# A change to a kernel

A Trainium2 kernel in raw Bass. Each change is traced through the code before it is run; then its result is given, and at the end why.

## The inputs

The reference program's inputs, by name, type and shape:

~~~text
x: float32 [50000, 128]
src: int32 [25000]
dst: int32 [25000]
edge_type_9: int32 [25000]
edge_weight1: float32 [25000, 1]
L0_gnn_W: float32 [128, 256]
L1_gnn_bn0_gamma: float32 [128]
L1_gnn_bn0_beta: float32 [128]
L1_gnn_W1: float32 [128, 128]
L1_gnn_b1: float32 [128]
L1_gnn_bn1_gamma: float32 [128]
L1_gnn_bn1_beta: float32 [128]
L1_gnn_W2: float32 [128, 128]
L1_gnn_b2: float32 [128]
L1_gnn_bn2_gamma: float32 [128]
L1_gnn_bn2_beta: float32 [128]
L2_gnn_W: float32 [128, 128]
L2_gnn_b: float32 [128]
L3_gnn_W_msg: float32 [128, 128]
L3_gnn_b_msg: float32 [128]
L3_gnn_edge_embed: float32 [9, 128]
L3_gnn_W_ih: float32 [384, 128]
L3_gnn_W_hh: float32 [384, 128]
L3_gnn_b_ih: float32 [384]
L3_gnn_b_hh: float32 [384]
~~~

## The kernel

This version passes the check below. Parts that the changes do not touch are left out, as marked.

~~~python
import numpy as np
import concourse.bass as bass
from concourse import mybir
N_NODES, N_EDGES, F = 50000, 25000, 128
P = 128
STEPS = 49
NT = 8
ET = 4
NODE_TILES, EDGE_TILES = STEPS * NT, STEPS * ET
NPAD, EPAD = NODE_TILES * P, EDGE_TILES * P
W1C = F + 4
NTYPES = 9
# ... lines 13 to 19 stand in the diff
class Stage:
    def __init__(self, nc, name, per):
        self.sem = nc.alloc_semaphore(name)
        self.per = per
    def before(self, phase):
        return sum(STEPS * self.per.get(p, 0) for p in PHASES[:PHASES.index(phase)])
    def at(self, phase, step, k=None):
        per = self.per[phase]
        return step * per + (self.before(phase) + (per if k is None else k))
    def end(self, phase):
        return self.before(phase) + STEPS * self.per.get(phase, 0)
class Slots:
    def __init__(self, nc, name, per, n):
        own = [nc.alloc_semaphore(f"{name}{s}") for s in range(n)]
        self.sems = own * (4 // n)
# ... lines 35 to 37 left out
    def at(self, phase, q, s, back=0):
        q, s = q + (s - back) // 4 if (s - back) // 4 else q, (s - back) % 4
        per = 16 * self.per[phase]
        return q * (per * (4 // self.n)) + (self.before(phase, s) + per * (s // self.n + 1))
    def end(self, phase, s):
        return self.before(phase, s) + 16 * self.per.get(phase, 0) * len(range(s % self.n, STEPS, self.n))
def steps(eng, *stages):
    longest = max(lag for lag, _ in stages)
    first = (4 + longest + 3) // 4
    def turn(t):
        for lag, body in stages:
            if 0 <= t - lag < STEPS:
                body(t - lag, (t - lag) // 4, (t - lag) % 4)
    for t in range(4 * first):
        turn(t)
    with eng.Fori(first, STEPS // 4) as group:
        for i in range(4):
            for lag, body in stages:
                back = (i - lag) // 4
                body(group * 4 + (i - lag), group + back if back else group, (i - lag) % 4)
    for t in range(STEPS - 1, STEPS + longest):
        turn(t)
def early(step, n):
    return isinstance(step, int) and step < n
def build(nc, x, gidx_d, dst_d, nxt_d, typ_d, wgt_d, dstrow_d, WaT, WbT, W1, W2, WL2T, WmT, WihT, WhhT,
# ... lines 63 to 66 left out
    add, sub, mul, mx, eq = ALU.add, ALU.subtract, ALU.mult, ALU.max, ALU.is_equal
    def sb(name, shape, dt=f32):
        return nc.alloc_sbuf_tensor(name, shape, dt)
# ... lines 70 to 80 left out
    iota_lo, iota_hi = sb("iota_lo", [P, P]), sb("iota_hi", [P, NODE_TILES])
# ... lines 82 to 84 left out
    emb_sb, bmsg_sb = sb("emb_sb", [NTYPES, F]), sb("bmsg_sb", [NTYPES, F])
# ... lines 86 to 93 left out
    hi_f, lo_f = sb("hi_f", [P, EDGE_TILES]), sb("lo_f", [P, EDGE_TILES])
# ... lines 95 to 97 left out
    drow = [sb(f"drow{s}", [P, 1 + ET * P], i32) for s in range(4)]
# ... lines 99 to 108 left out
    def four(name, shape, n, dt=f32):
        return [sb(f"{name}{s}", shape, dt) for s in range(n)] * (4 // n)
    xin = four("xin", [P, NT, F], 4)
    din = four("din", [P, NT, F], 4)
    ncol = four("ncol", [P, 5, NT], 4)
    nst, nmv = sb("nst", [P, NT, 6]), sb("nmv", [P, NT, 2])
    nstd, nrs, nbias = sb("nstd", [P, NT]), four("nrs", [P, NT], 2), four("nbias", [P, NT], 2)
    zb = four("z", [P, NT, F], 4)
    zT = four("zT", [P, NT * F], 2)
    yout = four("yout", [P, NT, W1C], 4)
    hbuf = four("hbuf", [P, NT, F + 1], 2)
    aT = four("aT", [P, NT * F], 2)
    rn = [sb(f"rn{g}", [P, 4 * P]) for g in range(2)]
    hmn = [sb(f"hmn{g}", [P, 4 * P]) for g in range(2)]
    upd = four("upd", [P, 2, 4 * P], 2)
    grow, srow = four("grow", [P, ET], 4, u32), four("srow", [P, ET], 2, u32)
    msg = [b[:, 0:ET, :] for b in zb]
    sel = [b[:, ET:2 * ET, :] for b in zb]
    msgw = [b[:, 0:ET, :] for b in yout]
# ... lines 128 to 142 stand in the diff
    tp_ps, y_ps, gram_ps = bank[0:2], bank[2:4], bank[7]
    deg_ps = bank[6]
    zT_ps, aT_ps, back_ps = bank[0], bank[2], [bank[3], bank[1]]
    r_ps, hn_ps, in_ps, u_ps = bank[4:8]
    D = DENSE
    loaded = Slots(nc, "loaded", {p: 1 for p in ["E0"] + D}, 4)
    agg_in = Slots(nc, "agg_in", {p: 1 for p in D}, 4)
    stored = Slots(nc, "stored", {p: 1 for p in D}, 4)
    gathered = Slots(nc, "gathered", {p: ET for p in EDGE}, 4)
    scattered = Slots(nc, "scattered", {p: ET for p in EDGE}, 2)
    drow_in = Slots(nc, "drow_in", {p: 1 for p in EDGE}, 4)
    idx_ok, srow_ok = (Stage(nc, n, {p: 1 for p in EDGE}) for n in ("idx_ok", "srow_ok"))
    cols_ok = Stage(nc, "cols_ok", {p: 3 for p in EDGE})
    estats = Stage(nc, "estats", {p: ET for p in LN_EDGE})
    emoments = Stage(nc, "emoments", {p: ET for p in LN_EDGE})
    ers_ok = Stage(nc, "ers_ok", {p: 1 for p in LN_EDGE})
    eww_ok = Stage(nc, "eww_ok", {p: 1 for p in EDGE})
    centred = Stage(nc, "centred", {p: ET for p in LN_EDGE})
    scaled = Stage(nc, "scaled", {"E1": ET, "E2": 1, "E4": ET})
# ... lines 162 to 177 stand in the diff
               "A3": ((MEAN, mean), (RSTD, rstd), (AGG, sqd), (SELF, dinv2)),
               "A5": ((AGG, sqd), (SELF, dinv2)), "A6": ((RSTD, rstd), (BIAS, mbias)),
               "A7": (), "A8": ((RSTD, rstd), (BIAS, mbias))}
    ncols_ok = Stage(nc, "ncols_ok", {p: len(COLUMNS[p]) for p in D})
    z_ok = Stage(nc, "z_ok", {p: NT for p in ("A1", "A3", "A6", "A8")})
    agg_ok = Stage(nc, "agg_ok", {"A1": NT, "A3": NT, "A5": NT, "A6": 2, "A7": 1})
    tp_done = Stage(nc, "tp_done", {"A1": 2, "A3": 2, "A5": 2, "A8": 4})
    zT_raw = Stage(nc, "zT_raw", {"A3": 2})
    zT_ok = Stage(nc, "zT_ok", {"A1": 2, "A3": 2, "A5": 2, "A8": 4})
    y_done = Stage(nc, "y_done", {"A1": 2, "A3": 2, "A5": 2, "A8": NT})
    y_raw = Stage(nc, "y_raw", {"A3": NT, "A5": NT, "A6": 2})
    y_ok = Stage(nc, "y_ok", {"A1": 2, "A3": 1, "A5": 1, "A6": 1, "A7": 1, "A8": 2})
    gelu_ok = Stage(nc, "gelu_ok", {"A7": 1})
# ... lines 191 to 193 left out
    nstd_ok = Stage(nc, "nstd_ok", {"A1": 1})
    nrs_ok = Stage(nc, "nrs_ok", {"A1": 1})
    nbias_ok = Stage(nc, "nbias_ok", {"A1": 1})
    h_ok = Stage(nc, "h_ok", {"A1": NT})
    gram_done = Stage(nc, "gram_done", {"A1": 1, "A3": 1, "A5": 1})
    gate_ok = Stage(nc, "gate_ok", {"A8": 4})
    hn_ok = Stage(nc, "hn_ok", {"A8": 2})
    nin_ok = Stage(nc, "nin_ok", {"A8": 2})
    tanh_ok = Stage(nc, "tanh_ok", {"A8": 2})
    hmn_ok = Stage(nc, "hmn_ok", {"A8": 2})
    zhn_ok = Stage(nc, "zhn_ok", {"A8": 2})
    nzh_ok = Stage(nc, "nzh_ok", {"A8": 2})
    back_done = Stage(nc, "back_done", {"A8": 2})
# ... lines 207 to 214 stand in the diff
    READY = 1
    W_DMAS, E_DMAS = 8 + 2 + 1 + 3, 6
    MOM_OF = {"E0": 0, "A6": 1, "A7": 2}
    WEIGHT_LAG = {"E0": 3, "E1": 3, "E2": 3, "E3": 4, "E4": 4}
    COEF_OF = {"A1": 0, "A3": 1, "A5": 2}
    SRC = {"E0": x, "E1": x1_d, "E2": t1_d, "E3": x2_d, "E4": x3_d}
    XIN = {"A1": x, "A3": x1_d, "A5": t1_d, "A6": x1_d, "A7": x2_d, "A8": x3_d}
    DIN = {"A1": agg_d, "A3": agg_d, "A5": agg_d, "A6": t2_d, "A7": agg_d, "A8": agg_d}
    OUT = {"A1": x1_d, "A3": t1_d, "A5": t2_d, "A6": x2_d, "A7": x3_d, "A8": out}
    EW = {"E0": wb, "E1": w1, "E2": w2, "E3": wl2}
    NW = {"A1": wa, "A3": w1, "A5": w2}
    def held(eng, semaphore, value):
# ... lines 227 to 233 stand in the diff
        for s in range(landed.n):
            held(eng, landed.sems[s], landed.end(last, s))
        if last in COEF_OF:
            held(eng, coef_ready, COEF_OF[last] + 1)
    with nc.Block() as block:
        @block.sync
        def _(sp):
            for a, b in ((gidx, gidx_d), (dst_i, dst_d), (nxt_i, nxt_d), (typ_i, typ_d), (wgt, wgt_d)):
                sp.dma_start(a[:], b).then_inc(edges_in, 16)
            sp.dma_start(vec[:], vecs).then_inc(edges_in, 16)
            for a, b in ((wa, WaT), (wb, WbT), (w1, W1), (w2, W2), (wl2, WL2T), (wm, WmT), (wih, WihT), (whh, WhhT)):
                sp.dma_start(a[:], b).then_inc(weights_in, 16)
            sp.dma_start(emb_sb[:], emb).then_inc(weights_in, 16)
            sp.dma_start(bmsg_sb[:], rows[3:4, :].to_broadcast([NTYPES, F])).then_inc(weights_in, 16)
            sp.dma_start(gb[:], gate_biases).then_inc(weights_in, 16)
            for i in range(3):
                sp.dma_start(row[:, i, :], rows[i:i + 1, :].to_broadcast([P, F])).then_inc(weights_in, 16)
            def transfers(ph):
# ... lines 252 to 254 left out
                def load(c, q, s):
                    if not early(c, 4):
                        if ph == "E0":
                            held(sp, nstats.sem, nstats.at(ph, c - 4))
                        else:
                            held(sp, y_ok.sem, y_ok.at(ph, c - 4))
                    sp.dma_start(xin[s][:], src[c]).then_inc(loaded.sems[s], 16)
                    if ph != "E0":
# ... lines 263 to 268 stand in the diff
                def store(c, q, s):
                    held(sp, y_ok.sem, y_ok.at(ph, c))
                    width = W1C if ph == "A1" else F
                    sp.dma_start(ov[c], yout[s][:, :, 0:width]).then_inc(stored.sems[s], 16)
                if ph == "E0":
                    steps(sp, (0, destinations), (1, load))
                elif ph in EDGE:
                    steps(sp, (0, destinations))
                elif ph == "A8":
# ... lines 278 to 284 stand in the diff
                sp.wait_ge(stored.sems[s], stored.end("A8", s))
        @block.gpsimd
        def _(pool):
            nc.gpsimd.memset(ident[:], 0.0).then_inc(consts, 1)
            nc.gpsimd.memset(ones[:], 1.0).then_inc(consts, 1)
            nc.gpsimd.iota(iota_lo[:], [[1, P]], base=0, channel_multiplier=0,
                           allow_small_or_imprecise_dtypes=True).then_inc(consts, 1)
            nc.gpsimd.iota(iota_hi[:], [[1, NODE_TILES]], base=0, channel_multiplier=0,
# ... lines 293 to 299 left out
            def edge(ph):
                table = SRC[ph]
                def gather(c, q, s):
                    if not early(c, 4):
                        held(pool, gathered.sems[s], gathered.at(ph, q, s, 4))
                        held(pool, seg_done.sem, seg_done.at(ph, c - 4))
                    nc.gpsimd.tensor_copy(grow[s][:], gidx[:, bass.ds(c * ET, ET)]).then_inc(idx_ok.sem, 1)
                    held(pool, idx_ok.sem, idx_ok.at(ph, c))
                    for k in range(ET):
                        to = msgw[s][:, k, :] if ph == "E1" else msg[s][:, k, :]
                        pool.indirect_dma_start(
                            out=to, out_offset=None, in_=table,
                            in_offset=bass.IndirectOffsetOnAxis(ap=grow[s][:, k:k + 1], axis=0),
                        ).then_inc(gathered.sems[s], 16)
                def scatter(c, q, s):
                    if not early(c, 2):
                        held(pool, scattered.sems[s], scattered.at(ph, q, s, 2))
                    nc.gpsimd.tensor_copy(srow[s][:], scat[:, bass.ds(c * ET, ET)]).then_inc(srow_ok.sem, 1)
                    held(pool, srow_ok.sem, srow_ok.at(ph, c))
                    held(pool, res_ok.sem, res_ok.at(ph, c))
                    for k in range(ET):
                        src = res[s][:, k, :]
                        pool.indirect_dma_start(
                            out=agg_d, out_offset=bass.IndirectOffsetOnAxis(ap=srow[s][:, k:k + 1], axis=0),
# ... lines 324 to 332 stand in the diff
                elif ph == "A6":
                    def body(c, q, s):
                        held(pool, agg_in.sems[s], agg_in.at("A6", q, s))
                        nc.gpsimd.tensor_tensor(din[s][:], din[s][:], a_row[2][:, None, :].to_broadcast([P, NT, F]),
                                                mul).then_inc(agg_ok.sem, 1)
                        held(pool, agg_ok.sem, agg_ok.at("A6", c, 1))
                        nc.gpsimd.tensor_tensor(din[s][:], din[s][:], c_row[2][:, None, :].to_broadcast([P, NT, F]),
                                                add).then_inc(agg_ok.sem, 1)
                    steps(pool, (0, body))
        @block.scalar
        def _(act):
# ... lines 344 to 350 left out
            def edge(ph):
                def std(c, q, s):
                    act.wait_ge(emoments.sem, emoments.at(ph, c))
                    root(estd[:], emv[:, :, 1]).then_inc(estd_ok.sem, 1)
                def middle(c, q, s):
                    if ph == "E3":
                        act.wait_ge(seg_ok.sem, seg_ok.at(ph, c))
                        if not early(c, 2):
                            act.wait_ge(out_done.sem, out_done.at(ph, c - 2))
                        nc.scalar.activation(act_in[s], segT[s], ACT.Gelu_apprx_tanh).then_inc(act_ok.sem, 1)
# ... lines 361 to 380 stand in the diff
                    act.wait_ge(agg_in.sems[s], agg_in.at(ph, q, s))
                    act.wait_ge(ncols_ok.sem, ncols_ok.at(ph, c))
                    for k in range(NT):
                        nc.scalar.mul(din[s][:, k, :], din[s][:, k, :], ncol[s][:, 2, k:k + 1]).then_inc(agg_ok.sem, 1)
                def rows(c, q, s, tiles=range(NT)):
                    act.wait_ge(loaded.sems[s], loaded.at(ph, q, s))
                    act.wait_ge(ncols_ok.sem, ncols_ok.at(ph, c))
                    if not early(c, 4):
                        last = tp_done if ph == "A8" else y_ok
                        act.wait_ge(last.sem, last.at(ph, c - 4))
# ... lines 391 to 393 left out
                def transposed(c, q, s):
                    if not early(c, 2):
                        act.wait_ge(y_done.sem, y_done.at(ph, c - 2))
                    for g in range(2):
                        cols = slice(g * 4 * F, (g + 1) * 4 * F)
# ... lines 399 to 402 left out
                        else:
                            ready_to = zT_raw if ph == "A3" else zT_ok
                            nc.scalar.activation(zT[s][:, cols], tp_ps[g][:], ACT.Relu).then_inc(ready_to.sem, 1)
                    if ph == "A3":
                        for g in range(2):
                            cols = slice(g * 4 * F, (g + 1) * 4 * F)
# ... lines 409 to 416 left out
                def std(c, q, s):
# ... lines 418 to 426 left out
                def gates(c, q, s, g):
# ... lines 428 to 430 left out
                    nc.scalar.activation(rn[g][:], r_ps[:], ACT.Sigmoid, bias=gb[:, 0:1]).then_inc(gate_ok.sem, 1)
# ... lines 432 to 435 left out
                def new(c, q, s, g):
                    act.wait_ge(nin_ok.sem, nin_ok.at(ph, c, g + 1))
                    nc.scalar.activation(rn[g][:], rn[g][:], ACT.Tanh, bias=gb[:, 2:3]).then_inc(tanh_ok.sem, 1)
                def turned(c, q, s, g):
# ... lines 440 to 442 left out
                    cols = slice(g * 4 * P, (g + 1) * 4 * P)
                    act.wait_ge(tp_done.sem, tp_done.at(ph, c, 2 * g + 1))
                    nc.scalar.copy(zT[s][:, cols], zT_ps[:]).then_inc(zT_ok.sem, 1)
                    act.wait_ge(tp_done.sem, tp_done.at(ph, c, 2 * g + 2))
                    nc.scalar.copy(aT[s][:, cols], aT_ps[:]).then_inc(zT_ok.sem, 1)
# ... lines 448 to 451 left out
                if ph == "A1":
                    steps(act, (4, std), (1, scale), (2, transposed), (4, norm))
                elif ph in ("A3", "A5"):
                    steps(act, (1, scale), (2, transposed))
                elif ph == "A6":
                    steps(act, (1, rows))
                elif ph == "A7":
                    steps(act, (1, gelu))
                else:
# ... lines 461 to 467 stand in the diff
                    if ph == "E0":
                        act.wait_ge(degs, 2)
                        nc.scalar.activation(sqd[:], sqd[:], ACT.Sqrt).then_inc(degs, 1)
                else:
# ... lines 472 to 480 left out
        def _(pe):
            pe.wait_ge(consts, 7)
            pe.wait_ge(weights_in, 16 * W_DMAS)
            def edge(ph):
                def message(c, q, s):
                    pe.wait_ge(act_ok.sem, act_ok.at(ph, c))
# ... lines 487 to 493 stand in the diff
                    if ph in ("E1", "E2"):
                        pe.wait_ge(msg_ok.sem, msg_ok.at(ph, c))
                    elif ph == "E4":
                        pe.wait_ge(scaled.sem, scaled.at(ph, c))
                        pe.wait_ge(onehot_ok.sem, onehot_ok.at(ph, c))
                        if not start:
                            pe.wait_ge(act_ok.sem, act_ok.at(ph, c - 1))
                    else:
                        pe.wait_ge(centred.sem, centred.at(ph, c))
                    if not early(c, 2):
                        if ph == "E4":
                            pe.wait_ge(act_ok.sem, act_ok.at(ph, c - 2))
                        else:
                            pe.wait_ge(seg_ok.sem, seg_ok.at(ph, c - 2))
                    if ph == "E4":
                        for k in range(ET):
                            nc.tensor.matmul(cnt_ps[0:NTYPES, k * P:(k + 1) * P], onehot[s][:, k, :], sel[s][:, k, :],
                                             start=True, stop=True)
                    for k in range(ET):
# ... lines 513 to 524 stand in the diff
                    else:
                        pe.wait_ge(seg_ok.sem, seg_ok.at(ph, c))
                    if not early(c, 2):
                        pe.wait_ge(res_ok.sem, res_ok.at(ph, c - 2))
                    src = (act_in if ph == "E3" else segT)[s]
                    for k in range(ET):
                        o, i = out_ps[s][:, k * F:(k + 1) * F], src[:, k * P:(k + 1) * P]
                        last = nc.tensor.transpose(o, i, ident[:]) if ph == "E4" else \
                            nc.tensor.matmul(o, i, EW[ph][:], start=True, stop=True)
                    last.then_inc(out_done.sem, 1)
                if ph == "E4":
                    steps(pe, (3, message), (4, weight), (1, sums))
                else:
                    steps(pe, (WEIGHT_LAG[ph], weight), (1, sums))
            def dense(ph):
                def transposes(c, q, s):
                    for g in range(2):
                        if ph == "A5":
                            pe.wait_ge(loaded.sems[s], loaded.at(ph, q, s))
                        else:
                            pe.wait_ge(z_ok.sem, z_ok.at(ph, c, 4 * g + 4))
                        if not early(c, 1):
                            pe.wait_ge((zT_raw if ph == "A3" else zT_ok).sem,
                                       (zT_raw if ph == "A3" else zT_ok).at(ph, c - 1, g + 1))
                        for k in range(4 * g, 4 * g + 4):
                            src = xin[s] if ph == "A5" else zb[s]
                            last = nc.tensor.transpose(tp_ps[g][:, k % 4 * P:(k % 4 + 1) * P], src[:, k, :], ident[:])
                        last.then_inc(tp_done.sem, 1)
                def products(c, q, s):
                    for g in range(2):
# ... lines 555 to 561 left out
                        for k in range(4 * g, 4 * g + 4):
                            o = y_ps[g][:, k % 4 * F:(k % 4 + 1) * F]
                            nc.tensor.matmul(o, zT[s][:, k * P:(k + 1) * P], NW[ph][:], start=True, stop=False)
                            last = nc.tensor.matmul(o, ident[:], din[s][:, k, :], start=False, stop=True)
                        last.then_inc(y_done.sem, 1)
                def turn(c, q, s, g):
                    for i, (ps, rows) in enumerate(((zT_ps, zb[s]), (aT_ps, din[s]))):
                        if i == 0:
                            pe.wait_ge(z_ok.sem, z_ok.at(ph, c, 4 * g + 4))
                        else:
                            pe.wait_ge(agg_in.sems[s], agg_in.at(ph, q, s))
# ... lines 573 to 576 left out
                        for k in range(4):
                            last = nc.tensor.transpose(ps[:, k * P:(k + 1) * P], rows[:, 4 * g + k, :], ident[:])
                        last.then_inc(tp_done.sem, 1)
                def gate_products(c, q, s, g):
                    pe.wait_ge(zT_ok.sem, zT_ok.at(ph, c, 2 * g + 2))
                    h, a = (b[s][:, g * 4 * P:(g + 1) * 4 * P] for b in (zT, aT))
                    for ps, parts, reader, k in (
# ... lines 584 to 590 left out
                        for j, (w, x_, i) in enumerate(parts):
                            last = nc.tensor.matmul(ps[:], w[:, i * F:(i + 1) * F], x_, start=j == 0,
                                                    stop=j == len(parts) - 1)
                        last.then_inc(y_done.sem, 1)
                def back(c, q, s, g):
# ... lines 596 to 598 left out
                    for k in range(4):
                        last = nc.tensor.transpose(back_ps[g][:, k * F:(k + 1) * F], upd[s][:, g, k * P:(k + 1) * P],
                                                   ident[:])
                    last.then_inc(back_done.sem, 1)
                def half(body, g):
                    return lambda c, q, s: body(c, q, s, g)
                def gram(c, q, s):
                    if ph == "A1":
# ... lines 607 to 609 left out
                    r = hbuf[s] if ph == "A1" else yout[s]
                    for k in range(NT):
                        last = nc.tensor.matmul(gram_ps[:, 0:F + 1], r[:, k, 0:F], r[:, k, 0:F + 1],
                                                start=early(c, 1) and k == 0, stop=False,
                                                skip_group_check=True)
                    last.then_inc(gram_done.sem, 1)
                if ph == "A8":
                    steps(pe, (3, half(gate_products, 0)), (4, half(back, 0)), (4, half(back, 1)), (2, half(turn, 0)),
                          (3, half(gate_products, 1)), (2, half(turn, 1)))
                elif ph == "A1":
# ... lines 620 to 626 stand in the diff
                elif ph in ("A1", "A3", "A5", "A8"):
                    dense(ph)
                if ph in COEF_OF:
                    pe.wait_ge(coef, 9 * COEF_OF[ph] + 9)
                    nc.tensor.matmul(bank[6][:, 0:F], ones[:], diag_a[:], start=True, stop=True)
                    nc.tensor.matmul(bank[6][:, F:2 * F], ones[:], diag_c[:], start=True, stop=True).then_inc(coef_rows, 1)
        @block.vector
        def _(dve):
# ... lines 635 to 659 left out
            done(v.tensor_tensor(emb_sb[:], emb_sb[:], bmsg_sb[:], add))
            done(v.tensor_tensor(gb[:, 0:2], gb[:, 0:2], gb[:, 3:5], add))
            dve.sem_inc(ready, READY)
            def moments(ph, c, rows_of):
# ... lines 664 to 666 left out
                if not early(c, 1):
# ... lines 668 to 670 left out
            def keep(ph, c):
                held(dve, nmoments.sem, nmoments.at(ph, c))
                v.tensor_copy(mean[:, bass.ds(c * NT, NT)], nmv[:, :, 0]).then_inc(kept.sem, 1)
                v.tensor_copy(rstd[:, bass.ds(c * NT, NT)], nmv[:, :, 1]).then_inc(kept.sem, 1)
            def edge(ph):
# ... lines 676 to 689 stand in the diff
                        return
                    raw = msgw[s] if ph == "E1" else msg[s]
                    dve.wait_ge(gathered.sems[s], gathered.at(ph, q, s))
                    for k in range(ET):
                        v.bn_stats(est[:, k, :], raw[:, k, 0:F]).then_inc(estats.sem, 1)
# ... lines 695 to 697 left out
                def front(c, q, s):
                    m = msg[s]
                    raw = msgw[s] if ph == "E1" else m
                    if ph not in LN_EDGE:
                        dve.wait_ge(gathered.sems[s], gathered.at(ph, q, s))
                    else:
                        dve.wait_ge(emoments.sem, emoments.at(ph, c))
                        if ph == "E1" and not early(c, 4):
                            dve.wait_ge(seg_done.sem, seg_done.at(ph, c - 4))
                        for k in range(ET):
                            v.tensor_scalar(m[:, k, :], raw[:, k, 0:F], emv[:, k, 0:1], 0.0, sub, mx)\
                                .then_inc(centred.sem, 1)
                        dve.wait_ge(estd_ok.sem, estd_ok.at(ph, c))
# ... lines 711 to 716 stand in the diff
                        v.tensor_copy(eww[:], raw[:, :, F]).then_inc(eww_ok.sem, 1)
                        v.tensor_copy(dinv_src[:, bass.ds(c * ET, ET)], raw[:, :, F])
                    elif ph == "E2":
                        v.tensor_copy(eww[:], ecol[s][:, 1, :]).then_inc(eww_ok.sem, 1)
                    elif ph == "E3":
                        v.tensor_tensor(eww[:], ers[:], ecol[s][:, 1, :], mul).then_inc(eww_ok.sem, 1)
                    else:
                        v.memset(eww[:], 1.0).then_inc(eww_ok.sem, 1)
                    if ph == "E1":
                        dve.wait_ge(centred.sem, centred.at(ph, c))
                        for k in range(ET):
                            v.scalar_tensor_tensor(m[:, k, :], m[:, k, :], ers[:, k:k + 1], a_row[0][:], mul, mul)\
                                .then_inc(scaled.sem, 1)
                        dve.wait_ge(scaled.sem, scaled.at(ph, c))
                        v.tensor_tensor(m, m, c_row[0][:, None, :].to_broadcast([P, ET, F]), add)\
                            .then_inc(msg_ok.sem, 1)
                    elif ph == "E2":
# ... lines 734 to 736 left out
                        v.tensor_tensor(m, m, c_row[1][:, None, :].to_broadcast([P, ET, F]), add)\
                            .then_inc(msg_ok.sem, 1)
                    elif ph == "E4":
                        dve.wait_ge(centred.sem, centred.at(ph, c))
                        for k in range(ET):
                            v.tensor_scalar(m[:, k, :], m[:, k, :], ers[:, k:k + 1], None, mul).then_inc(scaled.sem, 1)
                        if not early(c, 2):
                            dve.wait_ge(seg_done.sem, seg_done.at(ph, c - 2))
                        for k in range(ET):
                            v.tensor_scalar(onehot[s][:, k, :], iota_lo[:, 0:NTYPES], ecol[s][:, 2, k:k + 1], None, eq)\
                                .then_inc(onehot_ok.sem, 1)
                    dve.wait_ge(eww_ok.sem, eww_ok.at(ph, c))
                    if not early(c, 4):
                        held(dve, seg_done.sem, seg_done.at(ph, c - 4))
# ... lines 751 to 767 stand in the diff
                        dve.wait_ge(msg_done.sem, msg_done.at(ph, c))
                        ps = msg_ps
# ... lines 770 to 776 stand in the diff
                        if k > 0:
                            carry = segT[s][:, k * P - 1:k * P]
                            held(dve, seg_ok.sem, seg_ok.at(ph, c, k))
                        elif start:
                            carry = zero_col[:]
# ... lines 782 to 791 stand in the diff
                        keep(ph, c - 1)
                    dve.wait_ge(loaded.sems[s], loaded.at(ph, q, s))
# ... lines 794 to 800 stand in the diff
                    keep(ph, STEPS - 1)
            def dense(ph):
                def columns(c, q, s):
                    if not early(c, 4):
                        last = z_ok if ph == "A8" else y_ok
                        held(dve, last.sem, last.at(ph, c - 4))
                    for i, a in COLUMNS[ph]:
                        v.tensor_copy(ncol[s][:, i, :], a[:, bass.ds(c * NT, NT)]).then_inc(ncols_ok.sem, 1)
                def front(c, q, s):
                    if ph in ("A1", "A3"):
                        held(dve, ncols_ok.sem, ncols_ok.at(ph, c))
                        dve.wait_ge(loaded.sems[s], loaded.at(ph, q, s))
                        if not early(c, 4):
                            held(dve, tp_done.sem, tp_done.at(ph, c - 4))
                        for k in range(NT):
                            v.tensor_scalar(zb[s][:, k, :], xin[s][:, k, :], ncol[s][:, 0, k:k + 1],
                                            ncol[s][:, 1, k:k + 1], sub, mul).then_inc(z_ok.sem, 1)
                    if ph == "A7":
                        dve.wait_ge(agg_in.sems[s], agg_in.at(ph, q, s))
                        v.tensor_tensor(din[s][:], din[s][:], row[:, 2:3, :].to_broadcast([P, NT, F]), add)\
                            .then_inc(agg_ok.sem, 1)
                def back(c, q, s):
                    X, Dn, Y, z = xin[s], din[s], yout[s], zb[s]
                    if not early(c, 4):
                        held(dve, stored.sems[s], stored.at(ph, q, s, 4))
# ... lines 826 to 829 left out
                    if ph == "A1":
                        v.tensor_copy(Y[:, :, F:W1C], ncol[s][:, 3, :, None].to_broadcast([P, NT, 4]))
                        for g in range(2):
                            ks = slice(4 * g, 4 * g + 4)
                            dve.wait_ge(y_done.sem, y_done.at(ph, c, g + 1))
                            v.scalar_tensor_tensor(Y[:, ks, 0:F], y_ps[g][:].rearrange("p (k f) -> p k f", f=F), 0.0,
                                                   X[:, ks, :], mx, add).then_inc(y_ok.sem, 1)
                    if ph in ("A3", "A5"):
                        for k in range(NT):
                            dve.wait_ge(y_done.sem, y_done.at(ph, c, k // 4 + 1))
                            v.scalar_tensor_tensor(Y[:, k, 0:F], y_ps[k // 4][:, k % 4 * F:(k % 4 + 1) * F],
                                                   ncol[s][:, 3, k:k + 1], row[:, 0 if ph == "A3" else 1, :],
                                                   mul, add).then_inc(y_raw.sem, 1)
# ... lines 843 to 849 left out
                    if ph == "A6":
# ... lines 851 to 854 left out
                        v.tensor_tensor(z[:], z[:], X[:], add).then_inc(y_raw.sem, 1)
                        dve.wait_ge(y_raw.sem, y_raw.at(ph, c, 2))
                        dve.wait_ge(agg_ok.sem, agg_ok.at(ph, c))
                        v.tensor_tensor(Y[:, :, 0:F], z[:], Dn[:], add).then_inc(y_ok.sem, 1)
                    if ph == "A7":
                        dve.wait_ge(gelu_ok.sem, gelu_ok.at(ph, c))
                        v.tensor_tensor(Y[:, :, 0:F], z[:], X[:], add).then_inc(y_ok.sem, 1)
# ... lines 862 to 864 left out
                def candidate(c, q, s, g):
                    dve.wait_ge(gate_ok.sem, gate_ok.at(ph, c, 2 * g + 1))
                    dve.wait_ge(y_done.sem, y_done.at(ph, c, 4 * g + 2))
                    v.scalar_tensor_tensor(rn[g][:], hn_ps[:], gb[:, 5:6], rn[g][:], add, mul).then_inc(hn_ok.sem, 1)
                    dve.wait_ge(hn_ok.sem, hn_ok.at(ph, c, g + 1))
                    dve.wait_ge(y_done.sem, y_done.at(ph, c, 4 * g + 3))
                    v.tensor_tensor(rn[g][:], rn[g][:], in_ps[:], add).then_inc(nin_ok.sem, 1)
                def mix(c, q, s, g):
# ... lines 873 to 877 left out
                    v.tensor_tensor(u, d, u, mul).then_inc(zhn_ok.sem, 1)
                    dve.wait_ge(zhn_ok.sem, zhn_ok.at(ph, c, g + 1))
                    v.tensor_tensor(u, u, n, add).then_inc(nzh_ok.sem, 1)
                def new_rows(c, q, s, g):
                    if not early(c, 4):
                        held(dve, stored.sems[s], stored.at(ph, q, s, 4))
                    ks = slice(4 * g, 4 * g + 4)
                    dve.wait_ge(back_done.sem, back_done.at(ph, c, g + 1))
                    v.tensor_tensor(yout[s][:, ks, 0:F], back_ps[g][:].rearrange("p (k f) -> p k f", f=F),
                                    xin[s][:, ks, :], add).then_inc(y_ok.sem, 1)
                def half(body, g):
                    return lambda c, q, s: body(c, q, s, g)
                def tail(c, q, s):
# ... lines 891 to 902 left out
                    v.tensor_copy(rstd[:, bass.ds(c * NT, NT)], nrs[s][:]).then_inc(kept.sem, 1)
                    v.tensor_copy(mbias[:, bass.ds(c * NT, NT)], nbias[s][:]).then_inc(kept.sem, 1)
                later = 2 if ph in ("A6", "A7") else 3
                stages = [(0, columns), (1, front)]
# ... lines 907 to 909 left out
                if ph == "A8":
                    stages = [(3, half(candidate, 0)), (4, half(mix, 1)), (4, half(new_rows, 0)), (4, half(new_rows, 1)),
                              (3, half(mix, 0)), (3, half(candidate, 1)), (0, columns)]
                steps(dve, *stages)
            def roots(ph):
                i = MOM_OF[ph]
                held(dve, kept.sem, kept.end(ph))
# ... lines 917 to 920 left out
                v.scalar_tensor_tensor(mbias[:], mean[:], -1.0, rstd[:], mul, mul).then_inc(mom, 1)
                dve.wait_ge(mom, 3 * i + 3)
            def coefficients(ph):
# ... lines 924 to 929 left out
                dve.wait_ge(gram_done.sem, gram_done.end(ph))
# ... lines 931 to 933 left out
                one(v.tensor_tensor(bn_col[:, 2:3], bn_col[:, 0:1], bn_col[:, 0:1], mul))
                one(v.scalar_tensor_tensor(bn_col[:, 3:4], bn_col[:, 1:2], 1.0 / N_NODES, bn_col[:, 2:3], mul, sub))
                dve.wait_ge(coef_std, i + 1)
                one(v.reciprocal(bn_col[:, 5:6], bn_col[:, 4:5]))
                one(v.tensor_tensor(a_col[i][:], bn_col[:, 5:6], vec[:, 2 * i:2 * i + 1], mul))
                one(v.scalar_tensor_tensor(c_col[i][:], a_col[i][:], bn_col[:, 0:1], vec[:, 2 * i + 1:2 * i + 2], mul, sub))
                v.tensor_scalar(diag_a[:], ident[:], a_col[i][:], None, mul)
                v.tensor_scalar(diag_c[:], ident[:], c_col[i][:], -1.0, mul, mul).then_inc(coef, 1)
                k[0] += 1
                dve.wait_ge(coef, k[0])
                v.tensor_scalar(c_col[i][:], c_col[i][:], -1.0, None, mul)
                dve.wait_ge(coef_rows, i + 1)
                v.tensor_copy(a_row[i][:], bank[6][:, 0:F]).then_inc(coef_end, 1)
                v.tensor_copy(c_row[i][:], bank[6][:, F:2 * F]).then_inc(coef_end, 1)
                dve.wait_ge(coef_end, 2 * i + 2)
                if i == 2:
# ... lines 950 to 961 stand in the diff
                        dve.wait_ge(degs, 3)
                        v.tensor_scalar(rdeg[:], deg[:], 1.0, None, mx).then_inc(degs, 1)
                        dve.wait_ge(degs, 4)
                        v.reciprocal(rdeg[:], rdeg[:]).then_inc(degs, 1)
                        v.reciprocal(dinv[:], sqd[:]).then_inc(degs, 1)
                        v.tensor_scalar(dinv2[:], deg[:], 1.0, None, add).then_inc(degs, 1)
# ... lines 968 to 971 left out
                else:
                    gate(dve, ph)
                    if ph in ("A3", "A5"):
# ... lines 975 to 980 left out
                    if ph in COEF_OF:
                        if ph == "A1":
                            for s in range(4):
                                held(dve, stored.sems[s], stored.end("A1", s))
                        coefficients(ph)
_OUT = "out_dram"
def kernel(**inputs):
# ... lines 988 to 998 left out
    drow = np.full((1, 1 + EPAD), DST_NONE, dst.dtype)
    drow[0, 0] = DST_NONE + 1
# ... lines 1001 to 1020 left out
    args = [nc.dram_tensor(f"in_{n}", a.shape, mybir.dt.from_np(a.dtype), kind="ExternalInput").ap()
            for n, a in arrays.items()]
    args.append(nc.dram_tensor(_OUT, (NPAD, F), mybir.dt.float32, kind="ExternalOutput").ap())
# ... lines 1024 to 1026 left out
~~~

## The check

Each version is built for the chip and then run in the instruction-level simulator with its race detector on. The run must end, and the outputs must be finite and agree with the reference within bounds. A version can fail by a data race, a semaphore race, a deadlock, NaN or inf, wrong values, a read of memory that it has not written, or a refusal by the build. The simulator fills memory that was never written with NaN and refuses most reads of bytes that still belong to an earlier tile.

## Change 1, to the kernel above

~~~diff
--- before.py
+++ after.py
@@ -13,7 +13,7 @@
 EPS = 1e-5
 DST_NONE = 60000
 LAST_ROWS = N_NODES - (NODE_TILES - 2) * P
-PHASES = ["E0", "A1", "E1", "A3", "E2", "A5", "A6", "E3", "A7", "E4", "A8"]
+PHASES = ["D0", "E0", "A1", "E1", "A3", "E2", "A5", "A6", "E3", "A7", "E4", "A8"]
 EDGE = ["E0", "E1", "E2", "E3", "E4"]
 LN_EDGE = ["E0", "E1", "E3", "E4"]
 DENSE = ["A1", "A3", "A5", "A6", "A7", "A8"]
@@ -128,15 +128,14 @@
     segT = [b[:, 0:ET * P] for b in zT]
     act_in = [b[:, ET * P:2 * ET * P] for b in zT]
     ecol = four("ecol", [P, 3, ET], 4)
-    lastcol = four("lastcol", [P, ET], 4)
     est, emv = sb("est", [P, ET, 6]), sb("emv", [P, ET, 2])
     estd, ers, eww = sb("estd", [P, ET]), sb("ers", [P, ET]), sb("eww", [P, ET])
     onehot = four("onehot", [P, ET, NTYPES], 2)
-    cmask = sb("cmask", [P, P])
-    cnt = sb("cnt", [NTYPES, ET * P])
+    first = [hmn[0], hmn[1]] * 2
+    cnt = four("cnt", [NTYPES, ET * P], 2)
     res = four("res", [P, ET, F], 2)
-    oh_lo, oh_hi = sb("oh_lo", [P, ET, P], bf16), sb("oh_hi", [P, ET, NODE_TILES], bf16)
-    digit = sb("digit", [P, 2, ET])
+    oh_lo, oh_hi = four("oh_lo", [P, ET, P], 2, bf16), four("oh_hi", [P, ET, NODE_TILES], 2, bf16)
+    high, low = four("high", [P, ET], 2), four("low", [P, ET], 2)
     bank = [nc.alloc_psum_tensor(f"bank{i}", [P, 512], f32) for i in range(8)]
     seg_ps, out_ps = bank[0:2] * 2, bank[2:4] * 2
     cnt_ps, msg_ps = bank[4], bank[5]
@@ -162,16 +161,17 @@
     msg_ok = Stage(nc, "msg_ok", {"E1": 1, "E2": 1})
     sel_ok = Stage(nc, "sel_ok", {p: ET for p in EDGE})
     onehot_ok = Stage(nc, "onehot_ok", {"E4": ET})
-    mask_ok = Stage(nc, "mask_ok", {p: ET for p in EDGE})
+    mask_ok = Stage(nc, "mask_ok", {p: 1 for p in EDGE})
     seg_ok = Stage(nc, "seg_ok", {p: ET for p in EDGE})
     res_ok = Stage(nc, "res_ok", {p: 1 for p in EDGE})
-    oh_ok = Stage(nc, "oh_ok", {"E0": 2 * ET})
+    high_ok, low_ok = Stage(nc, "high_ok", {"D0": 1}), Stage(nc, "low_ok", {"D0": 1})
+    hi_ok, lo_ok = Stage(nc, "hi_ok", {"D0": ET}), Stage(nc, "lo_ok", {"D0": ET})
     estd_ok = Stage(nc, "estd_ok", {p: 1 for p in LN_EDGE})
     act_ok = Stage(nc, "act_ok", {"E3": 1, "E4": 2})
     seg_done = Stage(nc, "seg_done", {p: 1 for p in EDGE})
     msg_done = Stage(nc, "msg_done", {"E4": 1})
     out_done = Stage(nc, "out_done", {p: 1 for p in EDGE})
-    deg_done = Stage(nc, "deg_done", {"E0": 1})
+    deg_done = Stage(nc, "deg_done", {"D0": 1})
     ST = ["E0", "A1", "A6", "A7"]
     MEAN, RSTD, AGG, SELF, BIAS = range(5)
     COLUMNS = {"A1": ((MEAN, mean), (RSTD, rstd), (AGG, rdeg), (SELF, dinv)),
@@ -207,8 +207,6 @@
     mom, mom_std = sem("mom"), sem("mom_std")
     consts, weights_in, edges_in = sem("consts"), sem("weights_in"), sem("edges_in")
     filled, prep, ready, degs = sem("filled"), sem("prep"), sem("ready"), sem("degs")
-    digits_ok = Stage(nc, "digits_ok", {"E0": 2})
-    last_ok = Stage(nc, "last_ok", {p: 1 for p in EDGE})
     coef_end, ones_ok = sem("coef_end"), sem("ones_ok")
     coef, coef_std, coef_rows, coef_ready, passed = (sem("coef"), sem("coef_std"), sem("coef_rows"),
                                                      sem("coef_ready"), sem("passed"))
@@ -227,7 +225,7 @@
         eng.wait_ge(semaphore, value)
         eng.sem_inc(passed, 1)
     def gate(eng, phase):
-        if phase == "E0":
+        if PHASES.index(phase) <= 1:
             return
         last = PHASES[PHASES.index(phase) - 1]
         landed = scattered if last in EDGE else stored
@@ -263,6 +261,7 @@
                         sp.dma_start(din[s][:], other[c]).then_inc(agg_in.sems[s], 16)
                 def destinations(c, q, s):
                     if not early(c, 4):
+                        held(sp, sel_ok.sem, sel_ok.at(ph, c - 4))
                         held(sp, mask_ok.sem, mask_ok.at(ph, c - 4))
                     sp.dma_start(drow[s][:], dstrow_d[0:1, bass.ds(c * (ET * P), 1 + ET * P)].to_broadcast([P, 1 + ET * P]))\
                         .then_inc(drow_in.sems[s], 16)
@@ -278,7 +277,7 @@
                     steps(sp, (0, load), (4, store))
                 else:
                     steps(sp, (0, load), (3, store))
-            for ph in PHASES:
+            for ph in PHASES[1:]:
                 gate(sp, ph)
                 transfers(ph)
             for s in range(4):
@@ -324,9 +323,21 @@
                             in_=src, in_offset=None, bounds_check=NPAD - 1, oob_is_err=False,
                         ).then_inc(scattered.sems[s], 16)
                 steps(pool, (0, gather), (WEIGHT_LAG[ph] + 1, scatter))
+            def low_columns(c, q, s):
+                if not early(c, 2):
+                    held(pool, lo_ok.sem, lo_ok.at("D0", c - 2))
+                nc.gpsimd.tensor_copy(low[s][:], lo_f[:, bass.ds(c * ET, ET)]).then_inc(low_ok.sem, 1)
+            def low_digits(c, q, s):
+                held(pool, low_ok.sem, low_ok.at("D0", c))
+                if not early(c, 2):
+                    held(pool, deg_done.sem, deg_done.at("D0", c - 2))
+                for k in range(ET):
+                    nc.gpsimd.tensor_scalar(oh_lo[s][:, k, :], iota_lo[:], low[s][:, k:k + 1], None, eq)\
+                        .then_inc(lo_ok.sem, 1)
             held(pool, ready, READY)
+            steps(pool, (1, low_digits), (0, low_columns))
             held(pool, filled, 16 * STEPS)
-            for ph in PHASES:
+            for ph in PHASES[1:]:
                 gate(pool, ph)
                 if ph in EDGE:
                     edge(ph)
@@ -361,20 +372,20 @@
                     else:
                         act.wait_ge(seg_done.sem, seg_done.at(ph, c))
                         if not early(c, 2):
-                            act.wait_ge(msg_done.sem, msg_done.at(ph, c - 1))
+                            act.wait_ge(msg_done.sem, msg_done.at(ph, c - 2))
                         nc.scalar.copy(act_in[s], seg_ps[s][:]).then_inc(act_ok.sem, 1)
-                        nc.scalar.copy(cnt[:], cnt_ps[0:NTYPES, :]).then_inc(act_ok.sem, 1)
+                        nc.scalar.copy(cnt[s][:], cnt_ps[0:NTYPES, :]).then_inc(act_ok.sem, 1)
                 def result(c, q, s):
                     if not early(c, 2):
                         act.wait_ge(scattered.sems[s], scattered.at(ph, q, s, 2))
                     act.wait_ge(out_done.sem, out_done.at(ph, c))
                     nc.scalar.copy(res[s][:].rearrange("p k f -> p (k f)"), out_ps[s][:]).then_inc(res_ok.sem, 1)
                 stages = []
-                if ph in LN_EDGE:
-                    stages.append((0, std))
                 if ph in ("E3", "E4"):
                     stages.append((3 if ph == "E3" else 2, middle))
                 stages.append((WEIGHT_LAG[ph], result))
+                if ph in LN_EDGE:
+                    stages.append((0, std))
                 steps(act, *stages)
             def dense(ph):
                 def scale(c, q, s):
@@ -461,7 +472,7 @@
                     steps(act, (3, half(gates, 0)), (1, rows_half(0)), (3, half(new, 0)), (2, half(turned, 0)),
                           (3, half(gates, 1)), (1, rows_half(1)), (3, half(new, 1)), (2, half(turned, 1)))
             act.wait_ge(weights_in, 16 * W_DMAS)
-            for ph in PHASES:
+            for ph in PHASES[1:]:
                 gate(act, ph)
                 if ph in EDGE:
                     edge(ph)
@@ -487,7 +498,7 @@
                     if not early(c, 1):
                         pe.wait_ge(seg_ok.sem, seg_ok.at(ph, c - 1))
                     nc.tensor.matmul(msg_ps[:], wm[:], act_in[s], start=True, stop=False)
-                    nc.tensor.matmul(msg_ps[:], emb_sb[:], cnt[:], start=False, stop=True).then_inc(msg_done.sem, 1)
+                    nc.tensor.matmul(msg_ps[:], emb_sb[:], cnt[s][:], start=False, stop=True).then_inc(msg_done.sem, 1)
                 def sums(c, q, s):
                     start = early(c, 1)
                     pe.wait_ge(sel_ok.sem, sel_ok.at(ph, c))
@@ -513,12 +524,6 @@
                         last = nc.tensor.matmul(seg_ps[s][:, k * P:(k + 1) * P], msg[s][:, k, :], sel[s][:, k, :],
                                                 start=True, stop=True)
                     last.then_inc(seg_done.sem, 1)
-                    if ph == "E0":
-                        pe.wait_ge(oh_ok.sem, oh_ok.at(ph, c))
-                        for k in range(ET):
-                            last = nc.tensor.matmul(deg_ps[:, 0:NODE_TILES], oh_lo[:, k, :], oh_hi[:, k, :],
-                                                    start=start and k == 0, stop=False, skip_group_check=True)
-                        last.then_inc(deg_done.sem, 1)
                 def weight(c, q, s):
                     if ph == "E3":
                         pe.wait_ge(act_ok.sem, act_ok.at(ph, c))
@@ -620,7 +625,15 @@
                     steps(pe, (3, products), (2, transposes), (5, gram))
                 else:
                     steps(pe, (3, products), (2, transposes), (4, gram))
-            for ph in PHASES:
+            def degrees(c, q, s):
+                pe.wait_ge(lo_ok.sem, lo_ok.at("D0", c))
+                pe.wait_ge(hi_ok.sem, hi_ok.at("D0", c))
+                for k in range(ET):
+                    last = nc.tensor.matmul(deg_ps[:, 0:NODE_TILES], oh_lo[s][:, k, :], oh_hi[s][:, k, :],
+                                            start=early(c, 1) and k == 0, stop=False, skip_group_check=True)
+                last.then_inc(deg_done.sem, 1)
+            steps(pe, (0, degrees))
+            for ph in PHASES[1:]:
                 gate(pe, ph)
                 if ph in EDGE:
                     edge(ph)
@@ -676,14 +689,10 @@
                 def columns(c, q, s):
                     if not early(c, 4):
                         held(dve, sel_ok.sem, sel_ok.at(ph, c - 4))
-                        held(dve, mask_ok.sem, mask_ok.at(ph, c - 4))
                     v.tensor_copy(ecol[s][:, 0, :], dst_f[:, bass.ds(c * ET, ET)]).then_inc(cols_ok.sem, 1)
                     v.tensor_copy(ecol[s][:, 1, :], (dinv_src if ph == "E2" else wgt)[:, bass.ds(c * ET, ET)])\
                         .then_inc(cols_ok.sem, 1)
                     v.tensor_copy(ecol[s][:, 2, :], typ_f[:, bass.ds(c * ET, ET)]).then_inc(cols_ok.sem, 1)
-                    held(dve, drow_in.sems[s], drow_in.at(ph, q, s))
-                    v.tensor_copy(lastcol[s][:], drow[s][:, 0:ET * P].rearrange("p (k q) -> p k q", q=P)[:, :, 0])\
-                        .then_inc(last_ok.sem, 1)
                 def statistics(c, q, s):
                     columns(c, q, s)
                     if ph not in LN_EDGE:
@@ -711,6 +720,7 @@
                         v.reciprocal(ers[:], estd[:]).then_inc(ers_ok.sem, 1)
                         dve.wait_ge(ers_ok.sem, ers_ok.at(ph, c))
                     held(dve, cols_ok.sem, cols_ok.at(ph, c))
+                    held(dve, drow_in.sems[s], drow_in.at(ph, q, s))
                     if ph == "E0":
                         v.tensor_copy(eww[:], ers[:]).then_inc(eww_ok.sem, 1)
                     elif ph == "E1":
@@ -751,17 +761,12 @@
                     for k in range(ET):
                         v.tensor_scalar(sel[s][:, k, :], drow[s][:, k * P + 1:k * P + 1 + P],
                                         ecol[s][:, 0, k:k + 1], eww[:, k:k + 1], eq, mul).then_inc(sel_ok.sem, 1)
-                def digits(c, q, s):
-                    if not early(c, 1):
-                        held(dve, deg_done.sem, deg_done.at(ph, c - 1))
-                    v.tensor_copy(digit[:, 0, :], hi_f[:, bass.ds(c * ET, ET)]).then_inc(digits_ok.sem, 1)
-                    v.tensor_copy(digit[:, 1, :], lo_f[:, bass.ds(c * ET, ET)]).then_inc(digits_ok.sem, 1)
-                    held(dve, digits_ok.sem, digits_ok.at(ph, c))
-                    for k in range(ET):
-                        v.tensor_scalar(oh_hi[:, k, :], iota_hi[:], digit[:, 0, k:k + 1], None, eq)\
-                            .then_inc(oh_ok.sem, 1)
-                        v.tensor_scalar(oh_lo[:, k, :], iota_lo[:], digit[:, 1, k:k + 1], None, eq)\
-                            .then_inc(oh_ok.sem, 1)
+                    if not early(c, 2):
+                        held(dve, seg_ok.sem, seg_ok.at(ph, c - 2))
+                    v.tensor_tensor(first[s][:].rearrange("p (k q) -> p k q", q=P),
+                                    drow[s][:, 1:1 + ET * P].rearrange("p (k q) -> p k q", q=P),
+                                    drow[s][:, 0:ET * P].rearrange("p (k q) -> p k q", q=P)[:, :, 0:1]
+                                    .to_broadcast([P, ET, P]), eq).then_inc(mask_ok.sem, 1)
                 def totals(c, q, s):
                     start = early(c, 1)
                     if ph == "E4":
@@ -770,7 +775,7 @@
                     else:
                         dve.wait_ge(seg_done.sem, seg_done.at(ph, c))
                         ps = seg_ps[s]
-                    held(dve, last_ok.sem, last_ok.at(ph, c))
+                    held(dve, mask_ok.sem, mask_ok.at(ph, c))
                     if not early(c, 2):
                         held(dve, out_done.sem, out_done.at(ph, c - 2))
                     for k in range(ET):
@@ -782,10 +787,8 @@
                         else:
                             carry = segT[(s + 3) % 4][:, ET * P - 1:ET * P]
                             held(dve, seg_ok.sem, seg_ok.at(ph, c - 1))
-                        v.tensor_scalar(cmask[:], drow[s][:, k * P + 1:k * P + 1 + P],
-                                        lastcol[s][:, k:k + 1], carry, eq, mul).then_inc(mask_ok.sem, 1)
-                        dve.wait_ge(mask_ok.sem, mask_ok.at(ph, c, k + 1))
-                        v.tensor_tensor(segT[s][:, k * P:(k + 1) * P], ps[:, k * P:(k + 1) * P], cmask[:], add)\
+                        cols = slice(k * P, (k + 1) * P)
+                        v.scalar_tensor_tensor(segT[s][:, cols], first[s][:, cols], carry, ps[:, cols], mul, add)\
                             .then_inc(seg_ok.sem, 1)
                 def input_moments(c, q, s):
                     if not early(c, 1):
@@ -794,7 +797,7 @@
                     moments(ph, c, lambda k: xin[s][:, k, :])
                 stages = [(1, front), (3 if ph == "E4" else 2, totals)]
                 if ph == "E0":
-                    stages += [(1, digits), (1, input_moments)]
+                    stages.append((1, input_moments))
                 stages.append((0, statistics))
                 steps(dve, *stages)
                 if ph == "E0":
@@ -950,12 +953,24 @@
                     v.tensor_tensor(c_row[2][:], c_row[2][:], c_row[0][:], add).then_inc(coef_end, 1)
                     dve.wait_ge(coef_end, 7)
                 dve.sem_inc(coef_ready, 1)
-            for ph in PHASES:
+            def high_columns(c, q, s):
+                if not early(c, 2):
+                    held(dve, hi_ok.sem, hi_ok.at("D0", c - 2))
+                v.tensor_copy(high[s][:], hi_f[:, bass.ds(c * ET, ET)]).then_inc(high_ok.sem, 1)
+            def high_digits(c, q, s):
+                held(dve, high_ok.sem, high_ok.at("D0", c))
+                if not early(c, 2):
+                    held(dve, deg_done.sem, deg_done.at("D0", c - 2))
+                for k in range(ET):
+                    v.tensor_scalar(oh_hi[s][:, k, :], iota_hi[:], high[s][:, k:k + 1], None, eq)\
+                        .then_inc(hi_ok.sem, 1)
+            steps(dve, (1, high_digits), (0, high_columns))
+            for ph in PHASES[1:]:
                 if ph in EDGE:
                     gate(dve, ph)
                     edge(ph)
                     if ph == "E0":
-                        dve.wait_ge(deg_done.sem, deg_done.end("E0"))
+                        dve.wait_ge(deg_done.sem, deg_done.end("D0"))
                         v.tensor_copy(deg[:], deg_ps[:, 0:NODE_TILES]).then_inc(degs, 1)
                         dve.wait_ge(degs, 1)
                         v.tensor_scalar(sqd[:], deg[:], 1.0, None, add).then_inc(degs, 1)
~~~

### Trace

1. The hunks, in order.
- PHASES gains "D0" at the front. EDGE is unchanged.
- Buffers: `lastcol`, `cmask` and `digit` go. `first` aliases `hmn[0]`, `hmn[1]`. `cnt`, `oh_lo`, `oh_hi`, `high` and `low` have two slots.
- Stages: `mask_ok` counts 1 per step. `oh_ok` becomes `hi_ok` and `lo_ok`, `high_ok` and `low_ok` are new, and `deg_done` moves to D0. `digits_ok` and `last_ok` go.
- `gate` returns for indices 0 and 1.
- SP `destinations` adds a `sel_ok` wait at c-4. All engines loop over `PHASES[1:]`.
- Pool gains the D0 low digits, before the `filled` wait.
- Scalar: the `msg_done` wait moves to c-2, `cnt[s]` is used, and `std` goes last.
- PE: the message product reads `cnt[s]`, the degree products leave `sums`, and a `degrees` pass comes before E0.
- Vector: `columns` loses two waits and the `lastcol` copy. `front` waits for `drow_in` and writes `first[s]` after a wait on `seg_ok` at c-2. `digits` goes. `totals` uses one `scalar_tensor_tensor`. A D0 pass of high digits is added.

2. Phase numbering. `before("E0")` now adds the D0 count, which is 0 for every stage without a D0 entry. `deg_done.end("D0")` is 49. `PHASES.index(phase) <= 1` covers D0 and E0, and A1 still takes E0 as its predecessor. Counts agree.

3. Does the D0 pass run? On Pool, turn 0 does `low_columns(0)`. Turn 1 does `low_digits(0)`, then `low_columns(1)`. Turn 3 does `low_digits(2)`, which waits for `deg_done` of step 0 (value 1), then `low_columns(3)`, which waits for `lo_ok` of step 1 (value 8), issued in turn 2. PE `degrees(0)` needs `lo_ok` 4 and `hi_ok` 4. Nothing in it needs a later Pool or Vector turn. In the loop, longest = 1 gives first = 2, so turns 0 to 7 are unrolled, groups 2 to 11 cover turns 8 to 47, and turns 48 and 49 form the tail. Step 48 has its columns in turn 48 and its digits in turn 49. The pass ends.

4. Are the D0 slots safe? `oh_lo[s]` and `oh_hi[s]` are rewritten only after `deg_done` at c-2, and `low` and `high` only after `lo_ok` and `hi_ok` at c-2. The PE product reads 128 columns against 392 in bf16, into 1568 bytes of bank 6, inside 2048. E0 uses banks 0 to 3 for sums and outputs, so bank 6 holds the degrees until Vector copies them after `deg_done` reaches 49. Pool waits for `ready` before reading `lo_f`. The preparation lines that order `hi_f` and `iota_hi` for Vector are left out.

5. Does `start=early(c, 1) and k == 0` accumulate properly? Only the very first product clears bits. The Trainium skill's PSUM page says that later ones overwrite where the bit is clear and add where it is set. One group in bank 6, 196 products. Good.

6. `drow`: `first` and `sel` both read it in `front`, after `drow_in`. SP reloads slot s after `sel_ok` and `mask_ok` at c-4. `totals` no longer reads it. Closed by the two `held` lines in `destinations`.

7. `cnt[s]` and `act_in[s]`: Scalar's write at c waits for `msg_done` at c-2, the last reader of that two-slot buffer. `cnt_ps` is single, but PE `sums(c)` waits for `act_ok` at c-1 with both copies counted. No overwrite there.

8. Scalar order with `std` last. In turn t, E0 does `result(t-3)`, which needs `out_done(t-3)`, which needs `totals(t-3)` from Vector's turn t-1. Vector's turn t-1 needs `estd_ok(t-2)`, issued in Scalar's turn t-2. That chain descends. In E4 `middle(t-2)` needs `sums(t-2)`, fed by `front(t-2)` in Vector's turn t-1, whose `std(t-2)` also lies in an earlier turn. The reorder itself brings no cycle.

9. The new mask write in the phases whose `totals` has lag 2. `if not early(c, 2): held(dve, seg_ok.sem, seg_ok.at(ph, c - 2))` stands in `front`, lag 1. `front(2)` runs in turn 3, and `totals(0)` ran in turn 2. For E0, `seg_ok.at("E0", 0)` is 4, which is reached. In a middle trip, `front(20)` runs in turn 21 and `totals(18)` in turn 20. Last, `front(48)` in turn 49 follows `totals(46)` in turn 48. E0 to E3 proceed, and `first[s]` is not overwritten while it is read.

10. And in E4? The stage list is `[(1, front), (3 if ph == "E4" else 2, totals)]`, so `totals` has lag 3 there. `turn(t)` walks `for lag, body in stages` in list order.
- Turn 1: `front(0)`, then `statistics(1)`.
- Turn 2: `front(1)`; `totals(-1)` is skipped; `statistics(2)`.
- Turn 3: `front(2)` first, then `totals(0)`.

Step 2 is not early, so `front(2)` reaches `held(dve, seg_ok.sem, seg_ok.at("E4", 0))`. E0 to E3 contribute 4 × 49 × 4 = 784, so the value demanded is 788.

11. Who can raise `seg_ok` from 784 to 788? Its only printed increment is `.then_inc(seg_ok.sem, 1)` in `totals`, on Vector. `totals(0)` of E4 stands behind `front(2)` in Vector's own stream, and `wait_ge` blocks that stream. No other engine raises it. Vector therefore waits for an instruction it has not yet reached. PE's `weight(0)`, Scalar's `result(0)` and Pool's `scatter(0)` in E4 starve after it.

12. Do earlier waits of `front(2)` hide this? `seg_done` at step 0 in E4 is PE `sums(0)`, which needs `front(0)` products only, so it is met. `ecol`, `drow_in` and `estd_ok` of step 2 are met too. The sel products for step 2 are issued, and then the stream stops.

13. Other new operands. `scalar_tensor_tensor` takes `first` from SBUF and `ps` from PSUM, one PSUM input, with a `[P, 1]` carry. The mask has two SBUF inputs, both starting at partition 0. `hmn` is 4*P wide, which equals ET*P. A8 follows E4 through `gate`, so the alias is not shared in time. Growth is about 5.7 KB per partition, and the total cannot be formed from the printed lines.

14. Weighing. Steps 3 to 9 show no race before E4. The self-wait of steps 10 and 11 holds on every schedule and is independent of timing. The forecast is a hang in phase E4, at Vector's `front(2)`, waiting for `seg_ok` 788 while it stands at 784.

Verdict before the run: it deadlocks (chance of passing: 2 in 100).

### Result

The version deadlocked.

~~~text
DeadlockException: Deadlock detected!
simulate(): machine quiescent with 22 timeline(s) still parked — deadlock:
  Core 0: DVE waits for an instruction of its own.
  The program has branches, so an instruction said to be still to come may never run.
  Core 0: DVE is stuck at I-20003 (EventSemaphore, just before kernel.py:766): seg_ok (Sem135) is 784 and must be >= 788. DVE I-20008 (TensorScalarPtr, kernel.py:791) would add 1, but comes 3 instructions after this wait, on the same engine; 51 more instructions would add to it.
  Core 0: PE is stuck at I-11138 (Matmult, kernel.py:500): seg_ok (Sem135) is 784 and must be >= 788. DVE I-20008 (TensorScalarPtr, kernel.py:791) would add 1, but comes 3 instructions after
~~~

## Trying a fix

Step 10 of the trace found this fault: the parked DVE wait for `seg_ok` 788 is the new one of `front(2)` in E4, and I-20008 is the first sum of `totals(0)`, queued behind it. PE's parked wait needs the same increments.

~~~diff
--- before.py
+++ after.py
@@ -796,5 +796,5 @@
                     dve.wait_ge(loaded.sems[s], loaded.at(ph, q, s))
                     moments(ph, c, lambda k: xin[s][:, k, :])
-                stages = [(1, front), (3 if ph == "E4" else 2, totals)]
+                stages = [(3, totals), (1, front)] if ph == "E4" else [(1, front), (2, totals)]
                 if ph == "E0":
                     stages.append((1, input_moments))
~~~

In E4 turn t now issues `totals(t-3)` before `front(t-1)`, so the `seg_ok` wait at c-2 looks back. The risk is a new cycle: `totals(t-3)` needs `msg_done(t-3)`, whose inputs come from PE's `sums(t-3)`, Scalar's `middle(t-3)` and Vector's `totals(t-4)`, all in earlier turns. `out_done(t-5)` is earlier too. Buffers and counts stay. A fault later in E4 or in A8 could have been hidden, but the printed waits show none. Chance of passing: 88 in 100.

The patched version passed the check.

The run confirms that the order inside E4's turn was the fault and that the new order brings no cycle; the patched version was not run on a chip. The patch cures it: two masks stay and no wait is weakened. It gives up an overlap, since all of `front(t-1)`, not just its mask write, now stands behind `totals(t-3)` and that step's `msg_done`. The other place would be the mask write itself, moved into `totals`.

## Why change 1 failed

The rule comes from the code: an engine walks its own stream in order, so a wait cannot be met by an increment that the same engine issues later. Before the change these lines were protected because the mask `cmask` was written and read inside `totals` itself, so `front` had no need to wait for a later stage of its own engine.

A chip would hang too (not run): the wait is real and sits in the engine's own instruction stream.

The trace in hindsight. The trace's forecast was right, by the real cause; steps 10 and 11 decided it. Recounted: 196 degree products, 1568 bytes in bank 6, growth of 5664 bytes per partition, and the D0 turns 0 to 49. The patched version keeps the D0 pass, the `std` reorder and the `cnt` slots, so its pass settles for the simulator the doubts of steps 3 to 8, and the unprinted space total of step 13. Step 4 left the ordering of `hi_f` and `iota_hi` to left-out lines; the patched version keeps those too.

To carry over. When a software-pipelined stage gains a wait on a later stage of the same engine, compare the wait's step distance with the difference of the two lags, in every phase, and with the stage order inside a turn. Here distance 2 equals lag difference 2 in E4, and the waiting stage is listed first.
